# A change to a kernel

A Trainium2 kernel in raw Bass. Each change is traced through the code before it is run; then its result is given, and at the end why.

## The inputs

The reference program's inputs, by name, type and shape:

~~~text
x: float32 [4, 1024, 256]
ctx_1024: float32 [4, 77, 256]
mask_Bx1xS2_bf1: bool [4, 1, 77]
L0_attn_gamma: float32 [256]
L0_attn_w_qkv: float32 [3072, 256]
L0_attn_w_out: float32 [256, 1024]
L0_xattn_Wk: float32 [256, 256]
L0_xattn_bk: float32 [256]
L0_xattn_Wv: float32 [256, 256]
L0_xattn_bv: float32 [256]
L0_xattn_Wq: float32 [256, 256]
L0_xattn_bq: float32 [256]
L0_xattn_Wo: float32 [256, 256]
L0_xattn_bo: float32 [256]
L0_ffn_norm1_w: float32 [256]
L0_ffn_norm2_w: float32 [256]
L0_ffn_Wq: float32 [256, 256]
L0_ffn_Wdkv: float32 [128, 256]
L0_ffn_Wuk: float32 [256, 128]
L0_ffn_Wuv: float32 [256, 128]
L0_ffn_Wo: float32 [256, 256]
L0_ffn_ln_g: float32 [128]
L0_ffn_ln_b: float32 [128]
L0_ffn_gate_w: float32 [4, 256]
L0_ffn_gate_b: float32 [4]
L0_ffn_W1: float32 [4, 1024, 256]
L0_ffn_b1: float32 [4, 1024]
L0_ffn_W2: float32 [4, 256, 1024]
L0_ffn_b2: float32 [4, 256]
~~~

## The kernel

This version passes the check below. Parts that the changes do not touch are left out, as marked.

~~~python
from contextlib import ExitStack
import numpy as np
import concourse.bass as bass
from concourse import mybir
F32 = mybir.dt.float32
BF16 = mybir.dt.bfloat16
I32 = mybir.dt.int32
U32 = mybir.dt.uint32
U8 = mybir.dt.uint8
U16 = mybir.dt.uint16
ALU = mybir.AluOpType
ACT = mybir.ActivationFunctionType
AX = mybir.AxisListType
P = 128
BATCH, T, D = 4, 1024, 256
NT = T // P
KT = D // P
BANK = 512
HEADS, HD = 8, 128
XHEADS, XHD, CTX = 16, 16, 77
# ... lines 21 to 24 left out
EXPERTS, HID = 4, 1024
ROW_TILES = BATCH * NT
MOE_TILES = ROW_TILES + EXPERTS - 1
HK = HID // P
MASKED = -3.0e38
LIST = BATCH * T + P
# ... lines 31 to 33 left out
TURN_SELF, TURN_CROSS, TURN_CROSS_OUT, TURN_LATENT, TURN_NEXT, TURN_LATENT_OUT, TURN_GATE = range(7)
TURNS = 6
PROJ_SELF, PROJ_CROSS, PROJ_LATENT = range(3)
PROJS = 3
NORM_SELF, NORM_CROSS, NORM_LATENT, NORM_KV, NORM_NEXT, NORM_GATE = range(6)
NORMS = 5
HALF = NT // 2
# ... lines 41 to 53 left out
WIDE = 12
CHUNK_BANKS = (0, 1, 2, 6)
# ... lines 56 to 85 left out
def plan_banks():
    taken = {chunk_count(s, TURN_LEAD): chunk_count(s, TAKE_LEAD) + 1 for s in range(CHUNKS)}
    taken |= {turn_count(u, TURN_LEAD): turn_count(u, TAKE_LEAD) + 1 for u in range(len(UNITS))}
    banks, needs, last = [], [], {}
    for m in range(MAX_SLOTS):
        bank = m % 7 if m < WIDE else CHUNK_BANKS[m % 4]
        banks.append(bank)
        needs.append(taken[last[bank]] if bank in last else None)
        last[bank] = m
# ... lines 95 to 108 left out
class Count:
    def __init__(self, base=0):
        self.base, self.n = base, 0
    def __call__(self, more=1):
        self.n += more
        return self.base + self.n
DVE_STEPS, POOL_STEPS, ROUTE_STEPS = 52, 28, 16
def decoder_block(nc, d):
    with ExitStack() as ctx:
        def sb(name, shape, dt=F32):
            return ctx.enter_context(nc.sbuf_tensor(name, shape, dt))
# ... lines 120 to 127 stand in the diff
        ones_f = sb("ones_f", [1, P])
        gamma = sb("gamma", [P, KT])
        norm1 = sb("norm1", [P, KT])
# ... lines 131 to 136 left out
        gate_b = sb("gate_b", [P, EXPERTS])
# ... lines 138 to 146 left out
        xw_v = sb("xw_v", [P, KT, D])
        xw_o = sb("xw_o", [P, KT, D])
        mw_qd = sb("mw_qd", [P, KT, D + LAT])
# ... lines 150 to 156 stand in the diff
            (head_rows, "head_rows"), (rope_q, "rope_q"), (rope_k, "rope_k"), (tile_at, "tile_at"), (list_at, "list_at"),
            (pad_id, "pad_id"),
            (w_out, "w_out"), (xw_q, "xw_q"), (xw_k, "xw_k"), (xw_v, "xw_v"), (xw_o, "xw_o"),
            (mw_qd, "mw_qd"), (mw_kv, "mw_kv"), (mw_o, "mw_o"), (w_gate, "w_gate"),
        ]
        SCATTERS = 16 * NT
        FIRST_CONSTS, CONSTS = 16 * len(first_consts), 16 * (len(consts) + 1)
# ... lines 164 to 168 left out
        rows = sb("rows", [P, NT, D])
# ... lines 170 to 173 left out
        scale = sb("scale", [P, NT])
        scale2 = sb("scale2", [P, NT])
# ... lines 176 to 181 stand in the diff
        c_eps6 = sb("c_eps6", [P, NT])
        c_nhalf = sb("c_nhalf", [P, NT])
# ... lines 184 to 186 left out
        logits = sb("logits", [P, NT, EXPERTS])
        list_end = sb("list_end", [P, EXPERTS])
# ... lines 189 to 197 left out
        neg_max = sb("neg_max", [P, 2, NT])
# ... lines 199 to 261 left out
        late_t = r(KT, T)
        best = r(NT)
        onehot = r(NT, EXPERTS)
        onehot_b = r(NT, EXPERTS, dt=BF16)
        cum = [r(NT, EXPERTS) for _ in range(2)]
        dest_f = r(NT)
        dest = r(NT, dt=U32)
# ... lines 269 to 293 left out
        ps = ctx.enter_context(nc.psum_tensor("ps", [P, 8, BANK], F32))
# ... lines 295 to 306 left out
        turn_done = sem("turn_done")
        turn_taken = sem("turn_taken")
        qk_done = sem("qk_done")
        qk_taken = sem("qk_taken")
        v_done = sem("v_done")
# ... lines 312 to 317 stand in the diff
        pt_done = sem("pt_done")
        pt_taken = sem("pt_taken")
# ... lines 320 to 322 left out
        proj_added = sem("proj_added")
# ... lines 324 to 361 left out
        gate_done = sem("gate_done")
        zeros_out = sem("zeros_out")
        moe_w_in = sem("moe_w_in")
        counts_ready = sem("counts_ready")
        counts_done = sem("counts_done")
        route_step = sem("route_step")
        route_ready = sem("route_ready")
# ... lines 369 to 388 left out
        def _(sp):
# ... lines 390 to 403 left out
            sp.dma_start(d["out"][BATCH * T:BATCH * T + 2 * P, :].rearrange("(a p) n -> p a n", p=P),
                         xp[:, 0:1, :].to_broadcast([P, 2, D])).then_inc(zeros_out, 16)
            def batch_io(b, next_row):
# ... lines 407 to 412 left out
                sp.wait_ge(proj_added, b * (PROJS * NT) + NT)
                load_rows(next_row)
                sp.wait_ge(turn_done, b * (4 * TURNS) + 4 * TURN_NEXT + 4)
# ... lines 416 to 420 left out
            sp.wait_ge(mout_taken, BATCH * 4 * NG)
            sp.wait_ge(turn_taken, (BATCH - 1) * (4 * TURNS) + 4 * TURN_NEXT + 4)
# ... lines 423 to 432 left out
            sp.wait_ge(rows_scattered, SCATTERS * BATCH)
# ... lines 434 to 442 left out
            sp.wait_ge(lists_done, BATCH + 1)
# ... lines 444 to 457 left out
        def _(pool):
# ... lines 459 to 462 left out
            nc.gpsimd.memset(ones_b[:], 1.0).then_inc(consts_made, 1)
# ... lines 464 to 470 left out
            def part(tile, half):
# ... lines 472 to 475 left out
            def self_scales(step, b, use, halves=range(2)):
                for h in halves:
# ... lines 478 to 484 left out
                    nc.gpsimd.tensor_scalar(u, v, float(D) ** 0.5, 1e-12, ALU.mult, ALU.max).then_inc(pool_step, 1)
# ... lines 486 to 488 left out
                    nc.gpsimd.tensor_tensor(part(scale, h), u, part(c_root, h), ALU.mult).then_inc(scales_ready, 1)
            def layer_scales(step, b, use):
                for h in range(2):
                    pool.wait_ge(stats_ready, norm_count(b, use, h))
                    combine(step, part(tmp1, h), part(mv[:, :, 1], h), part(c_eps5, h), ALU.add)
                    nc.gpsimd.tensor_tensor(part(scale, h), part(tmp1, h), part(c_nhalf, h), ALU.pow).then_inc(scales_ready, 1)
            first = Count()
            self_scales(first, 0, NORM_SELF)
            for b in range(0, BATCH):
# ... lines 498 to 500 left out
                pool.wait_ge(rows_ready, b * (TURNS * NT) + (TURN_CROSS + 1) * NT)
                nc.gpsimd.tensor_tensor(xres, xres, bo[:].unsqueeze(1).to_broadcast([P, NT, D]), ALU.add).then_inc(bo_added, 1)
                for h in range(2):
                    var, u, v = part(mv[:, :, 1], h), part(tmp1, h), part(tmp2, h)
                    pool.wait_ge(stats_ready, norm_count(b, NORM_LATENT, h))
                    nc.gpsimd.tensor_scalar(v, var, 1.0 + 1e-6, 1e-6 * 1e-5, ALU.mult, ALU.add).then_inc(pool_step, 1)
                    pool.wait_ge(pool_step, step())
                    nc.gpsimd.tensor_tensor(part(scale2, h), v, part(c_nhalf, h), ALU.pow).then_inc(scales_ready, 1)
                    combine(step, u, var, part(c_eps5, h), ALU.add)
                    nc.gpsimd.tensor_tensor(part(scale, h), u, part(c_nhalf, h), ALU.pow).then_inc(xp_scaled, 1)
                pool.wait_ge(rows_ready, b * (TURNS * NT) + (TURN_LATENT + 1) * NT)
# ... lines 512 to 529 left out
                for h in range(2):
# ... lines 531 to 535 left out
                    nc.gpsimd.tensor_tensor(part(scale, h), u, part(c_nhalf, h), ALU.pow).then_inc(scales_ready, 1)
                assert step.n == POOL_STEPS, ("POOL_STEPS", step.n)
                pool.wait_ge(route_ready, b + 1)
                nc.gpsimd.tensor_tensor(pool_pause[:], c_half[:], c_half[:], ALU.add)
                place = [bass.IndirectOffsetOnAxis(ap=dest[:, t:t + 1], axis=0) for t in range(NT)]
                if b < BATCH - 1:
                    for t in range(NT):
                        pool.wait_ge(max_done, (b + 1) * (HEADS * NT) + SCATTER_AT[t])
                        nc.gpsimd.indirect_dma_start(d["sorted_rows"], place[t], rows[:, t, :], None).then_inc(rows_scattered, 16)
                        nc.gpsimd.indirect_dma_start(d["sorted_res"], place[t], xres_ids[:, t, :], None).then_inc(res_scattered, 16)
                else:
                    for t in range(NT):
                        nc.gpsimd.indirect_dma_start(d["sorted_rows"], place[t], rows[:, t, :], None).then_inc(rows_scattered, 16)
# ... lines 549 to 570 left out
        def _(act):
            act.wait_ge(first_in, FIRST_CONSTS)
            def turn_copy(b, use, dst, vec):
                for n in range(2):
                    for kt in range(KT):
                        i = KT * n + kt
                        act.wait_ge(turn_done, b * (4 * TURNS) + 4 * use + i + 1)
                        nc.scalar.activation(dst[:, kt, n * BANK:(n + 1) * BANK], ps[:, 4 + i, :], ACT.Copy,
                                             scale=vec[:, kt:kt + 1] if vec is not None else 1.0).then_inc(turn_taken, 1)
            turn_copy(0, TURN_SELF, turned_t, gamma)
            for b in range(0, BATCH):
                def take_qkv(h, par, qk=range(4), v=range(2)):
                    for i in qk:
# ... lines 584 to 590 stand in the diff
                                             ps[:, 4 + (4 + i) % 3, :], ACT.Copy).then_inc(v_taken, 1)
                def take_probs(h, part):
                    for u in range((12 * part) // 8, (12 * (part + 1)) // 8):
                        g, kb = (0, u) if u < 4 else (1, u - 4)
                        lo = max(kb - 4 * g, 0) * P
                        act.wait_ge(pt_done, b * (HEADS * 12) + h * 12 + u + 1)
                        if u >= 4:
                            act.wait_ge(pv_done, b * (HEADS * 12) + h * 12 + u - 3)
# ... lines 599 to 604 stand in the diff
                            take_probs(before, t)
                        n = (t + 1) * P
                        buf = 2 * (t % 2)
# ... lines 608 to 614 stand in the diff
                for i in range(0, HEADS // 2 - 1):
                    for u in range(2):
                        self_exps(i * 2 + u + 1, (u + 1) % 2, i * 2 + u)
                        take_qkv(i * 2 + u + 2, u % 2)
                self_exps(HEADS - 1, (HEADS - 1) % 2, HEADS - 2)
                for part in range(8):
                    take_probs(HEADS - 1, part)
                act.wait_ge(consts_in, CONSTS)
                turn_copy(b, TURN_CROSS, turned_t, None)
# ... lines 624 to 631 left out
                for n in range(2):
                    act.wait_ge(lat_turned, b * 2 + n + 1)
                    nc.scalar.activation(lat_t[:, n * BANK:(n + 1) * BANK], ps[:, 6 + n, :], ACT.Identity,
                                         scale=lat_gb[:, 0:1], bias=lat_gb[:, 1:2]).then_inc(lat_taken, 1)
# ... lines 636 to 663 left out
                for n in range(ITEMS + 2):
                    if n < ITEMS:
                        item_exps(n)
                    if n >= 2 and n - 1 in FIRST_ITEM:
# ... lines 668 to 674 stand in the diff
            def take_h(j, par):
                act.wait_ge(eh_done, j * 2 + 1)
                for k in range(4):
                    nc.scalar.activation(h_t[par][:, k, :], ps[:, 1 + 2 * par, k * P:(k + 1) * P], ACT.Relu,
                                         bias=b1_now[par][:, k:k + 1]).then_inc(eh_act, 1)
# ... lines 680 to 686 left out
        def _(pe):
            pe.wait_ge(first_in, FIRST_CONSTS)
            pe.wait_ge(consts_made, MADE)
            def keep_warm(count, bank, width=2):
                for _ in range(count):
                    nc.tensor.matmul(ps[:, bank, 0:width * D], ident[:], w_out[:, 0:width, :].rearrange("p a n -> p (a n)"),
# ... lines 693 to 699 stand in the diff
                for t in range(4 * n, 4 * n + 4):
                    pe.wait_ge(rows_ready, b * (TURNS * NT) + use * NT + t + 1)
                    for kt in range(KT):
                        last = nc.tensor.transpose(ps[:, 4 + KT * n + kt, (t % 4) * P:(t % 4 + 1) * P],
                                                   src[:, t, kt * P:(kt + 1) * P], ident[:])
                        if t % 4 == 3:
                            last.then_inc(turn_done, 1)
# ... lines 707 to 712 stand in the diff
                def turn(use):
                    turn_rows(b, use, rows)
                def turned(use, n):
                    pe.wait_ge(turn_taken, b * (4 * TURNS) + 4 * use + KT * (n + 1))
                def project(use, lhs, rhs, bias=None, turn_use=None):
                    for t in range(NT):
                        if turn_use is not None and t % HALF == 0:
                            turned(turn_use, t // HALF)
                        if t >= 4:
                            pe.wait_ge(proj_added, b * (PROJS * NT) + use * NT + t - 3)
# ... lines 723 to 729 left out
                def project_q(h, par, which=range(4)):
                    for i in which:
                        if i == 3:
                            pe.wait_ge(qk_taken, b * (4 * HEADS) + h * 4 + 1)
# ... lines 734 to 739 left out
                def project_v(h, par, which=range(2)):
                    for i in which:
                        pe.wait_ge(qk_taken, b * (4 * HEADS) + h * 4 + i + 2)
                        for t in range(4):
                            for kt in range(KT):
                                last = nc.tensor.matmul(ps[:, 4 + (4 + i) % 3, t * P:(t + 1) * P],
                                                        turned_t[:, kt, (4 * i + t) * P:(4 * i + t + 1) * P],
                                                        w_head[par][:, kt, 2 * HD:3 * HD],
                                                        start=(kt == 0), stop=(kt == KT - 1))
                        last.then_inc(v_done, 1)
                def scores(h, par, t):
                    n = (t + 1) * P
                    buf = 2 * (t % 2)
                    if t == 0:
                        pe.wait_ge(qk_taken, b * (4 * HEADS) + h * 4 + 4)
                    if not isinstance(h, int) or h * NT + t >= 2:
# ... lines 756 to 767 stand in the diff
                    g, kb = BLOCKS[u]
                    t0 = max(kb, 4 * g)
# ... lines 770 to 772 left out
                    for t in range(t0, 4 * g + 4):
                        last = nc.tensor.transpose(ps[:, 4 + u % 2, (t - 4 * g) * P:(t - 4 * g + 1) * P],
                                                   probs[par][:, TRI[t] + kb * P:TRI[t] + (kb + 1) * P], ident[:])
                    last.then_inc(pt_done, 1)
                def use_probs(h, par, u):
# ... lines 778 to 782 left out
                    nc.tensor.matmul(ps[:, 6 + g, lo:BANK], v_rows[par][:, kb, :], probs_t[u % 4][:, lo:BANK],
                                     start=(kb == 0), stop=True, skip_group_check=True).then_inc(pv_done, 1)
                def products(h, par, part):
                    for u in range((12 * part) // 8, (12 * (part + 1)) // 8):
# ... lines 787 to 789 left out
                    if part == 7:
                        use_probs(h, par, 11)
                def wait_weights(h_pairs, slot):
                    pe.wait_ge(w_in[slot], b * (16 * HEADS // 2) + 16 * h_pairs + 16)
# ... lines 794 to 809 stand in the diff
                        par = (u + 1) % 2
                        for t in range(NT):
# ... lines 812 to 898 left out
                def back(turn_use, src, taken, count):
                    pe.wait_ge(taken, count)
                    for t in range(NT):
                        if t >= 4:
                            pe.wait_ge(rows_ready, b * (TURNS * NT) + turn_use * NT + t - 3)
# ... lines 904 to 1059 left out
                        item_products(n, kb)
                turn_rows(b, TURN_NEXT, self_rows)
                back(TURN_LATENT_OUT, mout_t, mout_taken, b * (NG * 4) + NG * 4)
# ... lines 1063 to 1082 stand in the diff
                return pe.value_load(tile_ei[0:1, bass.ds(j, 1)], min_val=0, max_val=EXPERTS - 1)
            def turn_x(slot, landed):
                pe.wait_ge(ex_in[slot], landed)
                for kt in range(KT):
                    last = nc.tensor.transpose(ps[:, 0, kt * P:(kt + 1) * P], xs_in[slot][:, kt * P:(kt + 1) * P], ident[:])
# ... lines 1088 to 1128 left out
        def _(dve):
# ... lines 1130 to 1137 left out
            def row_stats(step, src, half):
                for t in range(HALF * half, HALF * (half + 1)):
                    last = nc.vector.bn_stats(stats[:, t, :], src[:, t, :])
                finish_stats(step, last, half)
            def normed_rows(b, use, half, src, dst, by, done):
                dve.wait_ge(scales_ready, norm_count(b, use, half))
                for t in range(HALF * half, HALF * (half + 1)):
                    nc.vector.tensor_scalar(dst[:, t, :], src[:, t, :], mv[:, t, 0:1], by[:, t:t + 1],
                                            ALU.subtract, ALU.mult).then_inc(done, 1)
            def self_norm(step, b, use):
                for h in range(2):
# ... lines 1149 to 1154 stand in the diff
            dve.wait_ge(consts_in, CONSTS)
            nc.vector.tensor_copy(list_end[:], list_at[:]).then_inc(dve_step, 1)
            dve.wait_ge(dve_step, first())
            for b in range(0, BATCH):
                step = Count(b * DVE_STEPS + first.n)
                def add_projection(use, src, dst, norm_rows):
                    count = b * (PROJS * NT) + use * NT
                    for t in range(NT):
                        dve.wait_ge(proj_done, count + t + 1)
                        nc.vector.tensor_tensor(dst[:, t, :], src[:, t, :], ps[:, t % 4, 0:D], ALU.add).then_inc(proj_added, 1)
                        if t % HALF >= 1:
                            dve.wait_ge(proj_added, count + t)
                            nc.vector.bn_stats(stats[:, t - 1, :], dst[:, t - 1, :])
                        if t % HALF == HALF - 1:
                            dve.wait_ge(proj_added, count + t + 1)
                            finish_stats(step, nc.vector.bn_stats(stats[:, t, :], dst[:, t, :]), t // HALF)
                        if t == HALF + 1:
                            norm_rows(0)
                    norm_rows(1)
                def tile_max(h, par, t):
# ... lines 1175 to 1183 stand in the diff
                def tile_norm(h, par, t):
                    n = (t + 1) * P
                    dve.wait_ge(inv_done, b * (HEADS * NT) + h * NT + t + 1)
                    nc.vector.tensor_scalar(probs[par][:, TRI[t]:TRI[t] + n], probs[par][:, TRI[t]:TRI[t] + n],
                                            inv_sum[:, par, t:t + 1], None, ALU.mult).then_inc(probs_done, 1)
                def take_out(h, g):
                    dve.wait_ge(pv_done, b * (HEADS * 12) + h * 12 + (4 if g == 0 else 12))
                    dve.wait_ge(consts_made, MADE)
                    nc.vector.tensor_copy(attn_t[:, h, g * BANK:(g + 1) * BANK] if isinstance(h, int) else
                                          attn_t[:, bass.ds(h, 1), g * BANK:(g + 1) * BANK].rearrange("p o n -> p (o n)"),
                                          ps[:, 6 + g, :]).then_inc(out_taken, 1)
                def head(h, par, before):
                    for t in range(NT):
                        tile_max(h, par, t)
# ... lines 1198 to 1209 stand in the diff
                        head(i * 2 + u + 1, (u + 1) % 2, i * 2 + u)
                masked = Count(b * 9)
# ... lines 1212 to 1215 left out
                nc.vector.tensor_scalar(drop, keep, -1.0, 1.0, ALU.mult, ALU.add)
                nc.vector.tensor_reduce(keep_part[:], keep, AX.X, ALU.add).then_inc(mask_step, 1)
                nc.vector.tensor_scalar(bv_kept, bv[:], keep_col[:], None, ALU.mult)
                nc.vector.tensor_copy(xv[:, :, XHD:XHD + 1], keep_col[:].unsqueeze(1).to_broadcast([CTX, XHEADS, 1])).then_inc(mask_step, 1)
# ... lines 1220 to 1223 left out
                for m in range(KT):
                    dve.wait_ge(xkv_done, b * 3 + m + 1)
                    nc.vector.scalar_tensor_tensor(xk_kept[:, m, :], ps[:, m, 0:CTX], bk[:, m:m + 1], keep,
                                                   ALU.add, ALU.mult).then_inc(xkv_taken, 1)
                dve.wait_ge(xkv_done, b * 3 + 3)
                nc.vector.scalar_tensor_tensor(xv[:, :, 0:XHD], ps[0:CTX, 2, 0:D].rearrange("p (h e) -> p h e", h=XHEADS), keep_col[:],
                                               bv_kept.rearrange("p (h e) -> p h e", h=XHEADS), ALU.mult, ALU.add).then_inc(xkv_taken, 1)
                take_out(HEADS - 1, 0)
                dve.wait_ge(xkv_taken, b * 3 + 2)
                nc.vector.tensor_reduce(xk_mean[:], xk_kept, AX.X, ALU.add).then_inc(mask_step, 1)
                take_out(HEADS - 1, 1)
                dve.wait_ge(mask_step, masked())
                nc.vector.tensor_scalar(xk_mean[:], xk_mean[:], keep_part[:], None, ALU.mult).then_inc(mask_step, 1)
                dve.wait_ge(mask_step, masked())
                for m in range(KT):
                    nc.vector.scalar_tensor_tensor(xk_kept[:, m, :], drop, xk_mean[:, m:m + 1], xk_kept[:, m, :],
                                                   ALU.mult, ALU.add).then_inc(mask_step, 1)
                dve.wait_ge(mask_step, masked(2))
                for i in range(2):
                    nc.vector.tensor_scalar(xk_blocks[:, :, i, :], xk_kept, head_rows[:, i:i + 1], None,
                                            ALU.mult).then_inc(xk_made, 1)
                dve.wait_ge(lists_done, b + 1)
                nc.vector.tensor_scalar(xres_ids[:, :, D:D + 2], xres_ids[:, :, D:D + 2], float(T), None, ALU.add).then_inc(dve_step, 1)
# ... lines 1247 to 1249 left out
                for i in range(4):
                    n, m = divmod(i, KT)
                    dve.wait_ge(xq_done, b * 4 + i + 1)
                    nc.vector.tensor_scalar(xq_t[:, m, n * BANK:(n + 1) * BANK], ps[:, i, :], bq[:, m:m + 1],
                                            float(XHD) ** -0.5, ALU.add, ALU.mult).then_inc(xq_taken, 1)
                def cross_out(c, j):
                    dve.wait_ge(xpv_done, b * (2 * NG) + NG * c + j + 1)
                    nc.vector.tensor_copy(xout_t[:, j, c * BANK:(c + 1) * BANK], ps[:, 6 + j % 2, :]).then_inc(xpv_taken, 1)
                for t in range(NT):
# ... lines 1259 to 1261 left out
                    nc.vector.tensor_reduce(neg, s4, AX.X, ALU.max, negate=True).then_inc(xneg_done, 1)
# ... lines 1263 to 1265 left out
                    nc.vector.tensor_tensor(xs[t % 2].rearrange("p (s h) c -> p s h c", s=NG), s4,
                                            neg.unsqueeze(3).to_broadcast([P, NG, GROUP, CTX]), ALU.add).then_inc(xs_taken, 1)
# ... lines 1268 to 1272 left out
                def back_rows(use, inv):
                    def heads(t):
                        return ps[:, t % 4, :].rearrange("p (h e) -> p h e", e=SLOT)
                    for t in range(NT + 1):
# ... lines 1277 to 1279 left out
                        if t >= 1:
                            dve.wait_ge(dve_step, step())
                            nc.vector.tensor_tensor(rows[:, t - 1, :].rearrange("p (h e) -> p h e", e=XHD), heads(t - 1)[:, :, 0:XHD],
                                                    inv[:, t - 1, :].unsqueeze(2).to_broadcast([P, XHEADS, XHD]),
                                                    ALU.mult).then_inc(rows_ready, 1)
# ... lines 1285 to 1290 left out
                nc.vector.tensor_copy(xp_norm[:, 1, :], scale[:]).then_inc(dve_step, 1)
                dve.wait_ge(dve_step, step())
                def rope(dst, bank, table, i):
# ... lines 1294 to 1298 left out
                    nc.vector.tensor_tensor(y, x, cos, ALU.mult).then_inc(dve_step, 1)
                    for a in range(2):
                        sin = table[:, 2 * i:2 * i + 2, MHD + a * half:MHD + (a + 1) * half].unsqueeze(2).to_broadcast(
                            [P, 2, MHEADS, half])
                        nc.vector.tensor_tensor(u[:, :, :, a * half:(a + 1) * half], x[:, :, :, (1 - a) * half:(2 - a) * half], sin,
                                                ALU.mult).then_inc(dve_step, 1)
                def roped(dst, i, turned, taken):
                    dve.wait_ge(dve_step, turned)
# ... lines 1307 to 1315 left out
                for slots, banks, table, done, taken, free in (
                        (q_slots, (2, 3, 4, 5), rope_q, mq_done, mq_taken, None),
                        (k_slots, K_BANK, rope_k, mk_done, mk_taken, mq_taken)):
                    for i in range(NT // 2):
# ... lines 1320 to 1325 left out
                        turned = step(3)
# ... lines 1327 to 1329 left out
                def max_chunk(s):
# ... lines 1331 to 1334 left out
                    for t, c in pieces:
                        n = cols_of(t, c)
                        part = max_part[:, t - HALF, j:j + 1] if t >= HALF else None
# ... lines 1338 to 1340 left out
                        if c < t // 4:
                            last = nc.vector.tensor_reduce(part, scores, AX.X, ALU.max)
                        else:
# ... lines 1344 to 1350 stand in the diff
                def take_max(u):
                    g, q = UNITS[u]
# ... lines 1353 to 1357 left out
                for s in range(CHUNKS):
# ... lines 1359 to 1365 left out
                    if s in XP_AFTER:
                        t = XP_AFTER.index(s)
                        dve.wait_ge(zeros_out, 16)
                        nc.vector.tensor_scalar(xp[:, t, :], xres[:, t, :], xp_norm[:, 0, t:t + 1], xp_norm[:, 1, t:t + 1],
                                                ALU.subtract, ALU.mult)
                take_max(len(UNITS) - 1)
                for h in range(2):
                    normed_rows(b, NORM_NEXT, h, xin, self_rows, scale, rows_ready)
                back_rows(1, minv)
                def gate_rows(h):
                    dve.wait_ge(scales_ready, norm_count(b, NORM_GATE, h))
                    for t in range(HALF * h, HALF * (h + 1)):
                        nc.vector.scalar_tensor_tensor(rows[:, t, :], xp[:, t, :], scale[:, t:t + 1], norm2[:], ALU.mult,
                                                       ALU.mult).then_inc(rows_ready, 1)
# ... lines 1380 to 1435 stand in the diff
                nc.vector.tensor_scalar(pad_row[:, D + i:D + i + 1], pad_id[:], float(BATCH * T + i * P), None, ALU.add).then_inc(table_step, 1)
            nc.vector.tensor_tensor(e_count, list_end[:], list_at[:], ALU.subtract).then_inc(table_step, 1)
            nc.vector.tensor_copy(pad_rowi, list_end[:]).then_inc(table_step, 1)
            dve.wait_ge(table_step, table(5))
            nc.vector.tensor_tensor(e_more, tile_at[:, 0:ROW_TILES].unsqueeze(1).to_broadcast([P, EXPERTS, ROW_TILES]),
                                    e_count.unsqueeze(2).to_broadcast([P, EXPERTS, ROW_TILES]), ALU.is_lt).then_inc(table_step, 1)
            dve.wait_ge(table_step, table())
            nc.vector.tensor_reduce(e_tiles, e_more, AX.X, ALU.add).then_inc(table_step, 1)
            nc.vector.memset(e_start, 0.0).then_inc(table_step, 1)
            dve.wait_ge(table_step, table(2))
            nc.vector.tensor_scalar(e_tiles, e_tiles, float(P), None, ALU.mult).then_inc(table_step, 1)
# ... lines 1447 to 1457 left out
            nc.vector.tensor_tensor(tile_place, tile_at[:].unsqueeze(1).to_broadcast(all_e), e_start.unsqueeze(2).to_broadcast(all_e),
                                    ALU.subtract).then_inc(table_step, 1)
            nc.vector.tensor_scalar(tile_list, tile_e, float(LIST), None, ALU.mult).then_inc(table_step, 1)
            dve.wait_ge(table_step, table(3))
            nc.vector.tensor_tensor(tile_of, tile_list.unsqueeze(1).to_broadcast(all_e), list_at[:].unsqueeze(2).to_broadcast(all_e),
                                    ALU.is_equal).then_inc(table_step, 1)
            nc.vector.tensor_tensor(tile_place, tile_place, e_count.unsqueeze(2).to_broadcast(all_e), ALU.min).then_inc(table_step, 1)
            dve.wait_ge(table_step, table(2))
            nc.vector.tensor_tensor(tile_place, tile_place, list_at[:].unsqueeze(2).to_broadcast(all_e), ALU.add).then_inc(table_step, 1)
            dve.wait_ge(table_step, table())
            nc.vector.tensor_tensor(tile_place, tile_place, tile_of, ALU.mult).then_inc(table_step, 1)
            dve.wait_ge(table_step, table())
            nc.vector.tensor_reduce(tile_row, tile_place.rearrange("p e j -> p j e"), AX.X, ALU.add).then_inc(table_step, 1)
# ... lines 1471 to 1517 left out
def arrange(x, ctx_1024, mask_Bx1xS2_bf1, L0_attn_gamma, L0_attn_w_qkv, L0_attn_w_out, L0_xattn_Wk, L0_xattn_bk,
# ... lines 1519 to 1521 left out
    def bf16_bits(a):
        return (np.ascontiguousarray(a, np.float32).view(np.uint32) >> 16).astype(np.uint16)
# ... lines 1524 to 1526 left out
    a = {
# ... lines 1528 to 1535 left out
        "bv": np.tile(L0_xattn_bv[places], (CTX, 1)),
        "bo": np.tile(L0_xattn_bo, (P, 1)),
        "norm2": np.tile(L0_ffn_norm2_w, (P, 1)),
        "gate_b": np.tile(L0_ffn_gate_b, (P, 1)),
# ... lines 1540 to 1548 left out
        "mw_kv": np.concatenate([L0_ffn_Wuk, L0_ffn_Wuv]).T,
        "mw_o": by_partition(L0_ffn_Wo.T),
        "w_gate": by_partition(L0_ffn_gate_w.T),
# ... lines 1552 to 1555 left out
    freq = (1.0 / np.float32(10000.0) ** (np.arange(half, dtype=np.float32) / np.float32(half))).astype(np.float32)
    ang = np.arange(T, dtype=np.float32)[:, None] * freq[None, :]
    sin, cos = np.sin(ang), np.cos(ang)
    table = np.concatenate([cos, cos, -sin, sin], 1).astype(np.float32).reshape(NT, P, 2 * MHD).transpose(1, 0, 2)
# ... lines 1560 to 1568 stand in the diff
        "rope_k": table,
        "tile_at": np.tile(np.arange(MOE_TILES, dtype=np.float32) * P, (P, 1)),
        "list_at": np.tile(np.arange(EXPERTS, dtype=np.float32) * LIST, (P, 1)),
        "pad_id": np.arange(P, dtype=np.float32)[:, None],
        "row_ids": np.repeat(np.arange(T, dtype=np.float32).reshape(NT, P).T[:, :, None] - T, 2, 2),
    }
    return {k: np.ascontiguousarray(v) for k, v in a.items()}
def kernel(**inputs):
    import concourse.bacc as bacc
    from concourse.bass_utils import run_bass_kernel_spmd
    arrays = arrange(**{k: np.asarray(v) for k, v in inputs.items()})
# ... lines 1580 to 1588 left out
~~~

## The check

Each version is built for the chip and then run in the instruction-level simulator with its race detector on. The run must end, and the outputs must be finite and agree with the reference within bounds. A version can fail by a data race, a semaphore race, a deadlock, NaN or inf, wrong values, a read of memory that it has not written, or a refusal by the build. The simulator fills memory that was never written with NaN and refuses most reads of bytes that still belong to an earlier tile. The race detector takes semaphore waits and drains, with what follows from them, as order. Queue order serves between TensorE's matmuls and transposes, except in the row-tile case below; on another engine it does not order a compute instruction's write after an earlier compute instruction's read, whatever the distance. It also counts as data races, when nothing orders them, two engines on one PSUM bank and 32-partition quadrant, reads included; two matmuls from different row tiles of one tiling mode into one bank and quadrant; and two Pool instructions in which different Q7 cores both read or both write the same 16 partitions, the cores being counted from each operand's start partition. A wait on an engine's compute instruction covers its earlier compute instructions. Most reads of SBUF or PSUM bytes last written under another tensor's name are refused, padding included.

## Change 1, to the kernel above

~~~diff
--- before.py
+++ after.py
@@ -120,8 +120,6 @@
         def sem(name):
             return ctx.enter_context(nc.semaphore(name))
         ident = sb("ident", [P, P])
-        ident_b = sb("ident_b", [P, P], BF16)
-        causal_b = sb("causal_b", [P, P], BF16)
         causal_wide = sb("causal_wide", [P, BANK])
         before_b = sb("before_b", [P, P], BF16)
         ones_b = sb("ones_b", [P, P], BF16)
@@ -150,7 +148,7 @@
         mw_kv = sb("mw_kv", [P, 2 * D])
         mw_o = sb("mw_o", [P, KT, D])
         w_gate = sb("w_gate", [P, KT, EXPERTS])
-        first_consts = [(ident, "ident"), (gamma, "gamma"), (ident_b, "ident_b"), (causal_b, "causal_b")]
+        first_consts = [(ident, "ident"), (gamma, "gamma")]
         consts = [
             (causal_wide, "causal_wide"), (before_b, "before_b"), (norm1, "norm1"), (lat_gb, "lat_gb"), (bq, "bq"),
             (bk, "bk"), (bv, "bv"), (bo, "bo"), (norm2, "norm2"), (gate_b, "gate_b"),
@@ -176,6 +174,7 @@
         tmp1 = sb("tmp1", [P, NT])
         tmp2 = sb("tmp2", [P, NT])
         pause = sb("pause", [P, 1])
+        low_part = sb("low_part", [P, 2])
         pool_pause = sb("pool_pause", [P, NT])
         lists_pause = sb("lists_pause", [P, NT])
         c_eps5 = sb("c_eps5", [P, NT])
@@ -312,6 +311,7 @@
         v_taken = sem("v_taken")
         scores_done = sem("scores_done")
         max_done = sem("max_done")
+        low_done = sem("low_done")
         exp_done = sem("exp_done")
         inv_done = sem("inv_done")
         probs_done = sem("probs_done")
@@ -584,7 +584,7 @@
                         act.wait_ge(qk_done, b * (4 * HEADS) + h * 4 + i + 1)
                         dst = (q_t if i < 2 else k_t)[par][:, (i % 2) * BANK:(i % 2 + 1) * BANK]
                         nc.scalar.activation(dst, ps[:, 4 + i % 3, :], ACT.Copy,
-                                             scale=float(HD) ** -0.5 if i < 2 else 1.0).then_inc(qk_taken, 1)
+                                             scale=-float(HD) ** -0.5 if i < 2 else 1.0).then_inc(qk_taken, 1)
                     for i in v:
                         act.wait_ge(v_done, b * (2 * HEADS) + h * 2 + i + 1)
                         nc.scalar.activation(v_rows[par][:, 4 * i:4 * i + 4, :].rearrange("p t e -> p (t e)"),
@@ -599,6 +599,8 @@
                         nc.scalar.activation(probs_t[u % 4][:, lo:BANK], ps[:, 4 + u % 2, lo:BANK], ACT.Copy).then_inc(pt_taken, 1)
                 def self_exps(h, par, before):
                     for t in range(NT):
+                        if before is None and t == 2 and b > 0:
+                            turn_copy(b - 1, TURN_GATE, late_t, None)
                         if before is None and t >= 2:
                             take_qkv(h + 1, 1 - par, [t - 2] if t < 6 else [], [t - 6] if t >= 6 else [])
                         if before is not None:
@@ -608,7 +610,7 @@
                         act.wait_ge(max_done, b * (HEADS * NT) + h * NT + t + 1)
                         nc.scalar.activation(probs[par][:, TRI[t]:TRI[t] + n],
                                              ps[:, buf:buf + 2, :].rearrange("p a n -> p (a n)")[:, 0:n], ACT.Exp,
-                                             bias=neg_max[:, par, t:t + 1],
+                                             bias=neg_max[:, par, t:t + 1], scale=-1.0,
                                              accum_out=row_sum[:, par, t:t + 1]).then_inc(exp_done, 1)
                 take_qkv(0, 0)
                 self_exps(0, 0, None)
@@ -668,7 +670,7 @@
                         unit_out(n - 2)
                 turn_copy(b, TURN_NEXT, turned_t, gamma)
                 turn_copy(b, TURN_LATENT_OUT, late_t, None)
-                turn_copy(b, TURN_GATE, late_t, None)
+            turn_copy(BATCH - 1, TURN_GATE, late_t, None)
             def take_x(j, par):
                 act.wait_ge(ex_turned, j + 1)
                 nc.scalar.activation(xs_t[par].rearrange("p a n -> p (a n)"), ps[:, 0, 0:KT * P], ACT.Copy).then_inc(ex_taken, 1)
@@ -693,7 +695,7 @@
                                      start=True, stop=True)
             WAITS = {TURN_CROSS: 3, TURN_LATENT: 5, TURN_GATE: 1}
             def turn_half(b, use, src, n):
-                if n == 1 and use in WAITS:
+                if n == 1 and use in WAITS and (use != TURN_GATE or b == BATCH - 1):
                     keep_warm(WAITS[use], 7)
                 if use == TURN_NEXT and n == 1:
                     pe.wait_ge(mout_taken, b * (NG * 4) + NG * 4)
@@ -707,6 +709,20 @@
             def turn_rows(b, use, src):
                 for n in range(2):
                     turn_half(b, use, src, n)
+            def gate_half(b, bank, n):
+                pe.wait_ge(turn_taken, b * (4 * TURNS) + 4 * TURN_GATE + KT * (n + 1))
+                for t in range(HALF * n, HALF * (n + 1)):
+                    for kt in range(KT):
+                        last = nc.tensor.matmul(ps[:, bank, t * EXPERTS:(t + 1) * EXPERTS], late_t[:, kt, t * P:(t + 1) * P],
+                                                w_gate[:, kt, :], start=(kt == 0), stop=(kt == KT - 1))
+                if n == 1:
+                    last.then_inc(gate_done, 1)
+            def count_rows(b):
+                pe.wait_ge(counts_ready, b + 1)
+                oh = onehot_b.rearrange("p t e -> p (t e)")
+                nc.tensor.matmul(ps[:, 7, 0:NT * EXPERTS], before_b[:], oh, start=True, stop=True)
+                nc.tensor.matmul(ps[:, 7, NT * EXPERTS:2 * NT * EXPERTS], ones_b[:], oh, start=True, stop=True,
+                                 skip_group_check=True).then_inc(counts_done, 1)
             turn_rows(0, TURN_SELF, self_rows)
             pe.wait_ge(turn_taken, 4 * TURN_SELF + 4)
             for b in range(0, BATCH):
@@ -756,12 +772,8 @@
                         pe.wait_ge(exp_done, b * (HEADS * NT) + h * NT + t - 1)
                     for c in range(0, n, BANK):
                         m = min(BANK, n - c)
-                        diag = c + m == n
                         last = nc.tensor.matmul(ps[:, buf + c // BANK, 0:m], q_t[par][:, t * P:(t + 1) * P],
                                                 k_t[par][:, c:c + m], start=True, stop=True)
-                        if diag:
-                            last = nc.tensor.matmul(ps[:, buf + c // BANK, m - P:m], ident_b[:], causal_b[:],
-                                                    start=False, stop=True, skip_group_check=True)
                     last.then_inc(scores_done, 1)
                 BLOCKS = [(0, kb) for kb in range(4)] + [(1, kb) for kb in range(8)]
                 def turn_probs(h, par, u):
@@ -794,16 +806,29 @@
                 wait_weights(0, 0)
                 project_q(0, 0)
                 project_v(0, 0)
+                if b > 0:
+                    pe.wait_ge(proj_added, b * (PROJS * NT))
                 scores(0, 0, 0)
                 scores(0, 0, 1)
                 wait_weights(0, 1)
                 pe.wait_ge(v_taken, b * (2 * HEADS) + 2)
+                if b > 0:
+                    turn_rows(b - 1, TURN_GATE, rows)
+                    pe.wait_ge(turn_taken, (b - 1) * (4 * TURNS) + 4 * TURN_GATE + 1)
                 for t in range(2, NT):
                     if t < 6:
                         project_q(1, 1, [t - 2])
                     else:
                         project_v(1, 1, [t - 6])
                     scores(0, 0, t)
+                    if b > 0 and t == 2:
+                        pe.wait_ge(turn_taken, (b - 1) * (4 * TURNS) + 4 * TURN_GATE + 4)
+                        gate_half(b - 1, 7, 0)
+                        gate_half(b - 1, 7, 1)
+                    if b > 0 and t == 4:
+                        count_rows(b - 1)
+                if b > 0:
+                    pe.wait_ge(route_ready, b)
                 for i in range(0, HEADS // 2 - 1):
                     for u in range(2):
                         h = i * 2 + u + 1
@@ -1063,20 +1088,11 @@
                 turned(TURN_NEXT, 1)
                 turn(TURN_LATENT_OUT)
                 project(PROJ_LATENT, [late_t[:, k, :] for k in range(KT)], [mw_o[:, k, :] for k in range(KT)], None, TURN_LATENT_OUT)
-                for t in range(NT):
-                    if t % HALF == 0:
-                        turn_half(b, TURN_GATE, rows, t // HALF)
-                        turned(TURN_GATE, t // HALF)
-                    for kt in range(KT):
-                        last = nc.tensor.matmul(ps[:, 0, t * EXPERTS:(t + 1) * EXPERTS], late_t[:, kt, t * P:(t + 1) * P],
-                                                w_gate[:, kt, :], start=(kt == 0), stop=(kt == KT - 1))
-                last.then_inc(gate_done, 1)
-                keep_warm(2, 6)
-                pe.wait_ge(counts_ready, b + 1)
-                oh = onehot_b.rearrange("p t e -> p (t e)")
-                nc.tensor.matmul(ps[:, 7, 0:NT * EXPERTS], before_b[:], oh, start=True, stop=True)
-                nc.tensor.matmul(ps[:, 7, NT * EXPERTS:2 * NT * EXPERTS], ones_b[:], oh, start=True, stop=True,
-                                 skip_group_check=True).then_inc(counts_done, 1)
+            for n in range(2):
+                turn_half(BATCH - 1, TURN_GATE, rows, n)
+                gate_half(BATCH - 1, 0, n)
+            keep_warm(2, 6)
+            count_rows(BATCH - 1)
             pe.wait_ge(tables_ready, 1)
             pe.wait_ge(moe_w_in, 64)
             def expert_of(j):
@@ -1149,6 +1165,56 @@
                     row_stats(step, xin, h)
                 for h in range(2):
                     normed_rows(b, use, h, xin, self_rows, scale, rows_ready)
+            def route_logits(b, bank, route):
+                dve.wait_ge(gate_done, b + 1)
+                nc.vector.tensor_tensor(logits[:], ps[:, bank, 0:NT * EXPERTS].rearrange("p (t e) -> p t e", t=NT),
+                                        gate_b[:].unsqueeze(1).to_broadcast([P, NT, EXPERTS]), ALU.add).then_inc(route_step, 1)
+                dve.wait_ge(route_step, route())
+                nc.vector.tensor_reduce(best, logits[:], AX.X, ALU.max).then_inc(route_step, 1)
+                dve.wait_ge(route_step, route())
+                nc.vector.tensor_tensor(logits[:], logits[:], best.unsqueeze(2).to_broadcast([P, NT, EXPERTS]),
+                                        ALU.is_equal).then_inc(route_step, 1)
+                dve.wait_ge(route_step, route())
+                nc.vector.memset(pause[:], 0.0)
+                nc.vector.tensor_copy(onehot[:, :, 0], logits[:, :, 0])
+                nc.vector.tensor_copy(best, logits[:, :, 0]).then_inc(route_step, 1)
+                dve.wait_ge(route_step, route())
+                for e in range(1, EXPERTS):
+                    nc.vector.tensor_tensor(onehot[:, :, e], logits[:, :, e], best, ALU.is_gt)
+                    nc.vector.tensor_tensor(best, best, logits[:, :, e], ALU.max).then_inc(route_step, 1)
+                    dve.wait_ge(route_step, route())
+                nc.vector.memset(pause[:], 0.0)
+                nc.vector.tensor_copy(onehot_b, onehot).then_inc(counts_ready, 1)
+            def route_places(b, route):
+                dve.wait_ge(counts_done, b + 1)
+                before = ps[:, 7, 0:NT * EXPERTS].rearrange("p (t e) -> p t e", t=NT)
+                counts = ps[:, 7, NT * EXPERTS:2 * NT * EXPERTS].rearrange("p (t e) -> p t e", t=NT)
+                nc.vector.memset(pause[:], 0.0)
+                nc.vector.tensor_copy(cum[0], counts).then_inc(route_step, 1)
+                dve.wait_ge(route_step, route())
+                cur, shift = 0, 1
+                while shift < NT:
+                    nc.vector.memset(pause[:], 0.0)
+                    nc.vector.tensor_copy(cum[1 - cur][:, 0:shift, :], cum[cur][:, 0:shift, :])
+                    nc.vector.tensor_tensor(cum[1 - cur][:, shift:, :], cum[cur][:, shift:, :], cum[cur][:, 0:NT - shift, :],
+                                            ALU.add).then_inc(route_step, 1)
+                    dve.wait_ge(route_step, route())
+                    cur, shift = 1 - cur, 2 * shift
+                total, other = cum[cur], cum[1 - cur]
+                nc.vector.tensor_tensor(other, total, counts, ALU.subtract).then_inc(route_step, 1)
+                dve.wait_ge(route_step, route())
+                nc.vector.tensor_tensor(other, other, before, ALU.add).then_inc(route_step, 1)
+                dve.wait_ge(route_step, route())
+                nc.vector.tensor_tensor(other, other, list_end[:].unsqueeze(1).to_broadcast([P, NT, EXPERTS]), ALU.add).then_inc(route_step, 1)
+                dve.wait_ge(route_step, route())
+                nc.vector.tensor_tensor(other, other, onehot, ALU.mult)
+                nc.vector.tensor_tensor(list_end[:], list_end[:], total[:, NT - 1, :], ALU.add).then_inc(route_step, 1)
+                dve.wait_ge(route_step, route())
+                nc.vector.tensor_reduce(dest_f, other, AX.X, ALU.add).then_inc(route_step, 1)
+                dve.wait_ge(route_step, route())
+                nc.vector.memset(pause[:], 0.0)
+                nc.vector.tensor_copy(dest, dest_f).then_inc(route_ready, 1)
+                assert route.n == ROUTE_STEPS, ("ROUTE_STEPS", route.n)
             first = Count()
             dve.wait_ge(x_in, 16)
             self_norm(first, 0, NORM_SELF)
@@ -1175,9 +1241,14 @@
                     n = (t + 1) * P
                     buf = 2 * (t % 2)
                     dve.wait_ge(scores_done, b * (HEADS * NT) + h * NT + t + 1)
-                    nc.vector.tensor_reduce(neg_max[:, par, t:t + 1],
-                                            ps[:, buf:buf + 2, :].rearrange("p a n -> p (a n)")[:, 0:n],
-                                            AX.X, ALU.max, negate=True).then_inc(max_done, 1)
+                    if t >= HALF:
+                        nc.vector.tensor_reduce(low_part[:, t % 2:t % 2 + 1], ps[:, buf, :], AX.X, ALU.min).then_inc(low_done, 1)
+                        dve.wait_ge(low_done, b * (HEADS * HALF) + h * HALF + t - HALF + 1)
+                        n -= BANK
+                        buf += 1
+                    nc.vector.tensor_tensor_reduce(ps[:, buf, 0:n], ps[:, buf, 0:n], causal_wide[:, BANK - n:BANK], 1.0,
+                                                   low_part[:, t % 2:t % 2 + 1] if t >= HALF else -MASKED, ALU.add, ALU.min,
+                                                   neg_max[:, par, t:t + 1]).then_inc(max_done, 1)
                 def tile_inv(h, par, t):
                     dve.wait_ge(exp_done, b * (HEADS * NT) + h * NT + t + 1)
                     nc.vector.reciprocal(inv_sum[:, par, t:t + 1], row_sum[:, par, t:t + 1]).then_inc(inv_done, 1)
@@ -1198,12 +1269,17 @@
                         if t > 0:
                             tile_inv(h, par, t - 1)
                             tile_norm(h, par, t - 1)
+                        if before is None and b > 0 and t == 2:
+                            route_logits(b - 1, 7, route)
+                        if before is None and b > 0 and t == 4:
+                            route_places(b - 1, route)
                         if before is not None and t == 5:
                             take_out(before, 0)
                     tile_inv(h, par, NT - 1)
                     tile_norm(h, par, NT - 1)
                     if before is not None:
                         take_out(before, 1)
+                route = Count((b - 1) * ROUTE_STEPS)
                 head(0, 0, None)
                 for i in range(0, HEADS // 2 - 1):
                     for u in range(2):
@@ -1344,7 +1420,7 @@
                             if s >= 2:
                                 dve.wait_ge(ms_taken, b * MAX_SLOTS + chunk_count(s - 2, TAKE_LEAD) + 1)
                             last = nc.vector.tensor_tensor_reduce(max_junk[s % 2][:, at:at + n], scores, causal_wide[:, BANK - n:BANK], 1.0,
-                                                                  part if c == 1 else MASKED, ALU.add, ALU.max,
+                                                                  part if c == 1 else MASKED, ALU.subtract, ALU.max,
                                                                   max_stack[:, unit_of(FIRST_CHUNK, s) % 2, t % 2, j, 0:1])
                         at += n
                     last.then_inc(ms_taken, 1)
@@ -1380,56 +1456,10 @@
                 add_projection(PROJ_LATENT, xp, xp, gate_rows)
                 for t in range(NT):
                     nc.vector.tensor_tensor(xres[:, t, :], xres[:, t, :], xp[:, t, :], ALU.add)
-                route = Count(b * ROUTE_STEPS)
-                dve.wait_ge(gate_done, b + 1)
-                nc.vector.tensor_tensor(logits[:], ps[:, 0, 0:NT * EXPERTS].rearrange("p (t e) -> p t e", t=NT),
-                                        gate_b[:].unsqueeze(1).to_broadcast([P, NT, EXPERTS]), ALU.add).then_inc(route_step, 1)
-                dve.wait_ge(route_step, route())
-                nc.vector.tensor_reduce(best, logits[:], AX.X, ALU.max).then_inc(route_step, 1)
-                dve.wait_ge(route_step, route())
-                nc.vector.tensor_tensor(logits[:], logits[:], best.unsqueeze(2).to_broadcast([P, NT, EXPERTS]),
-                                        ALU.is_equal).then_inc(route_step, 1)
-                dve.wait_ge(route_step, route())
-                nc.vector.memset(pause[:], 0.0)
-                nc.vector.tensor_copy(onehot[:, :, 0], logits[:, :, 0])
-                nc.vector.tensor_copy(best, logits[:, :, 0]).then_inc(route_step, 1)
-                dve.wait_ge(route_step, route())
-                for e in range(1, EXPERTS):
-                    nc.vector.tensor_tensor(onehot[:, :, e], logits[:, :, e], best, ALU.is_gt)
-                    nc.vector.tensor_tensor(best, best, logits[:, :, e], ALU.max).then_inc(route_step, 1)
-                    dve.wait_ge(route_step, route())
-                nc.vector.memset(pause[:], 0.0)
-                nc.vector.tensor_copy(onehot_b, onehot).then_inc(counts_ready, 1)
-                dve.wait_ge(counts_done, b + 1)
-                before = ps[:, 7, 0:NT * EXPERTS].rearrange("p (t e) -> p t e", t=NT)
-                counts = ps[:, 7, NT * EXPERTS:2 * NT * EXPERTS].rearrange("p (t e) -> p t e", t=NT)
-                nc.vector.memset(pause[:], 0.0)
-                nc.vector.tensor_copy(cum[0], counts).then_inc(route_step, 1)
-                dve.wait_ge(route_step, route())
-                cur, shift = 0, 1
-                while shift < NT:
-                    nc.vector.memset(pause[:], 0.0)
-                    nc.vector.tensor_copy(cum[1 - cur][:, 0:shift, :], cum[cur][:, 0:shift, :])
-                    nc.vector.tensor_tensor(cum[1 - cur][:, shift:, :], cum[cur][:, shift:, :], cum[cur][:, 0:NT - shift, :],
-                                            ALU.add).then_inc(route_step, 1)
-                    dve.wait_ge(route_step, route())
-                    cur, shift = 1 - cur, 2 * shift
-                total, other = cum[cur], cum[1 - cur]
-                nc.vector.tensor_tensor(other, total, counts, ALU.subtract).then_inc(route_step, 1)
-                dve.wait_ge(route_step, route())
-                nc.vector.tensor_tensor(other, other, before, ALU.add).then_inc(route_step, 1)
-                dve.wait_ge(route_step, route())
-                nc.vector.tensor_tensor(other, other, list_end[:].unsqueeze(1).to_broadcast([P, NT, EXPERTS]), ALU.add).then_inc(route_step, 1)
-                dve.wait_ge(route_step, route())
-                nc.vector.tensor_tensor(other, other, onehot, ALU.mult)
-                nc.vector.tensor_tensor(list_end[:], list_end[:], total[:, NT - 1, :], ALU.add).then_inc(route_step, 1)
-                dve.wait_ge(route_step, route())
-                nc.vector.tensor_reduce(dest_f, other, AX.X, ALU.add).then_inc(route_step, 1)
-                dve.wait_ge(route_step, route())
-                nc.vector.memset(pause[:], 0.0)
-                nc.vector.tensor_copy(dest, dest_f).then_inc(route_ready, 1)
                 assert step.n == DVE_STEPS, ("DVE_STEPS", step.n)
-                assert route.n == ROUTE_STEPS, ("ROUTE_STEPS", route.n)
+            route = Count((BATCH - 1) * ROUTE_STEPS)
+            route_logits(BATCH - 1, 0, route)
+            route_places(BATCH - 1, route)
             table = Count()
             nc.vector.memset(pad_row[:, 0:D], 0.0).then_inc(table_step, 1)
             for i in range(2):
@@ -1560,9 +1590,7 @@
     upper = np.triu(np.full((P, P), MASKED, np.float32), 1)
     a |= {
         "ident": np.eye(P, dtype=np.float32),
-        "ident_b": bf16_bits(np.eye(P)),
-        "causal_b": bf16_bits(upper),
-        "causal_wide": np.concatenate([np.zeros((P, BANK - P), np.float32), upper], 1),
+        "causal_wide": np.concatenate([np.zeros((P, BANK - P), np.float32), -upper], 1),
         "before_b": bf16_bits(np.triu(np.ones((P, P)), 1)),
         "head_rows": np.tile(np.kron(np.eye(2, dtype=np.float32), np.ones((XHD, 1), np.float32)), (NG, 1)),
         "rope_q": table * np.float32(MHD ** -0.5),
~~~

### Trace

1. Hunks in order.
- `ident_b` and `causal_b` go, along with their DMAs. `low_part` [P,2] and `low_done` come in.
- Q is scaled by `-float(HD) ** -0.5`, and Exp gets `scale=-1.0`.
- ACT's TURN_GATE copy for batch b-1 moves into head 0 of batch b, at t=2. The last batch keeps its copy after the loop.
- PE gains `gate_half` and `count_rows`. The gate of b-1 uses bank 7 inside head 0; the last gate uses bank 0. The mask matmul goes. Waits on `proj_added` and `route_ready` come in.
- DVE gains `route_logits` and `route_places`. `tile_max` becomes an in-place PSUM `tensor_tensor_reduce`.
- `causal_wide` changes sign, and the latent chunk maximum changes ADD to SUBTRACT.

2. Constants. `FIRST_CONSTS` is `16 * len(first_consts)`, now 32, and follows the list. DVE reads `causal_wide` in head 0 of batch 0, and `dve.wait_ge(consts_in, CONSTS)` stands before the batch loop. SBUF loses 512 bytes per partition and gains 8 plus padding. Whether a hidden line still names `ident_b` cannot be seen.

3. Arithmetic. Python parses `-float(HD) ** -0.5` as -(128 ** -0.5), so PSUM holds -s. `-upper` is +3e38 above the diagonal and -0.0 elsewhere.
- At t=0, n=128: `causal_wide[:, 384:512]` is the triangle, the seed is `-MASKED` = 3e38, and the minimum of -s is -max(s).
- Exp computes exp(-(-s + mask) + neg_max) = exp(s - mask - max), zero where masked.
- At t=3, n=512: the whole table, with its triangle on the last 128 columns.
- At t=4, buf=0: bank 0 is reduced whole into `low_part[:,0]`, then n=128 on bank 1 with the triangle.
- At t=7: n=512 on bank 3.
No overflow arises, since 3e38 plus a modest score is below the fp32 maximum. The latent chunk computes score - 3e38 with its maximum seeded by -3e38, which equals the old sum.

4. Operands of the new reduce: one PSUM input, one SBUF input, fp32 output to PSUM. The Trainium skill's page "PSUM — Partial Sum Buffer" allows VectorE one PSUM tensor input and 4-byte writes. A pointer seed was already used by the chunk maximum (`part if c == 1`). The next matmul into that bank has `start=True`, so bits left over do not matter.

5. Is `low_part` read before it lands? The reduce increments `low_done`, and DVE waits b*32 + h*4 + t-3: 1 for h=0, t=4; 4 for t=7; 5 for h=1, t=4. These match one increment per tile. Is it overwritten too early? Slot 0, read at t=4, is rewritten at t=6. Between them `tile_inv(4)` at t=5 waits `exp_done`, and that Exp waited for the `max_done` of tile 4. This chain orders the write after the read. The same chain covers t=6 to the next head's t=4.

6. Score banks. DVE writes in place, ACT reads after `max_done`, and PE rewrites the pair after `exp_done` h*8+t-1, which covers tile t-2. At batch entry, tiles 0 and 1 lack that wait, but banks 0 to 3 last held PROJ_LATENT. `pe.wait_ge(proj_added, b * (PROJS * NT))` is 24 for b=1, every add of batch 0. That closes it.

7. Banks 4 to 7 on entry at b=1. `project_q(0, 0)` writes banks 4, 5, 6, 4. The last users are the TURN_LATENT_OUT transposes, and `project` called `turned(..., 1)`, which waits all four copies. Then `turn_rows(0, TURN_GATE, rows)` writes banks 4 to 7, after the `v_taken` wait of 18; ACT takes q and k before v, so banks 4, 5, 6 are free. TURN_GATE=6 and TURNS=6, so its slots are counts 25 to 28, the otherwise unused SELF slot of batch 1. Its rows wait is 48+t+1, and `gate_rows` supplies those counts.

8. Bank 4 is reused by `project_q(1, 1, [0])` after `turn_taken` 25. At t=2 PE waits 28 before `gate_half` writes bank 7, and before t=3 uses bank 5. Head 0 has no products, so bank 7 holds nothing else. `route_logits` reads it; `count_rows` overwrites it after `counts_ready`, which follows that read through the `route_step` waits. `use_probs` comes after `pe.wait_ge(route_ready, b)`, hence after `route_places` has read `before` and `counts`.

9. Can the new waits form a cycle?
- ACT does Exps 0 and 1, then copies the gate turns. PE issued those after scores 0 and 1, needing `v_taken`, `wait_weights(0, 1)` and the rows wait, whose counts `gate_rows` supplies.
- PE then does q projection 0 and scores 2 (`exp_done` 1), waits 28, runs the gate and raises `gate_done`.
- DVE at t=2 has already issued max 2, inverse 1 and norm 1, so Exp 2 is not held by routing.
- PE scores 4 needs Exp 2, available. `count_rows` needs `counts_ready` from DVE t=2.
- DVE reaches `route_places` after max 4, whose scores precede `count_rows` on PE.
- Pool waits `route_ready`, while nothing printed in head 0 waits for Pool.
No cycle appears.

10. Step count: the logits part makes 7 calls; the places part makes 1, then 3 for shifts 1, 2, 4, then 5 more: 16. The base is (b-1)*16, and 48 for the last. `DVE_STEPS` did not include routing. `Count(-16)` at b=0 is never called.

11. Buffers living longer. `rows` is read by the gate transposes in batch b, and the next visible DVE rewrite of `rows` is in cross attention, after later PE signals. `late_t` is rewritten by ACT after `turn_done` of transposes queued behind the PROJ_LATENT matmuls. `dest` is rewritten only on the later route of the next batch; previous scatters still precede it through the cross phase.

12. Arena aliasing. `late_t`, `onehot`, `cum` and `dest` come from `r(...)`, and the layout is left out. In the passing code `dest` already survived into the next batch's heads, because Pool scattered there on `SCATTER_AT`. First q, k and v copies could also overlap the old DVE routing. But Exps 0 and 1 formerly came after routing, so `probs` sharing bytes with `late_t` or `cum` is not excluded by printed lines.

13. ACT may now write `q_t[0]` while DVE still adds PROJ_LATENT rows 4 to 7 from `xp`. In batch 0 the `xp` bytes feed the zeros DMA, awaited only by `dve.wait_ge(zeros_out, 16)` far after the q copies. This speaks against `xp` sharing with `q_t`.

14. Tail. `turn_half`, `gate_half` on bank 0, `keep_warm(2, 6)` and `count_rows` follow the old order. Rows 0 to 3 become ready after add 5, so bank 0's last add (t=4) precedes the gate matmul. `xres` adds precede `route_ready` on DVE, and a wait on it covers them.

15. Weighing. No printed line yields a fault. The riskiest new access is the gate and count use of bank 7 within head 0, closed by `pe.wait_ge(turn_taken, ... + 4)` before it and `pe.wait_ge(route_ready, b)` after it. The residual risk is unseen arena sharing, which would appear as a data race. The forecast is a pass.

Verdict before the run: it passes the check (chance of passing: 74 in 100).

### Result

The version passed the check. It also gave the right result on a Trainium2 chip.

## Why change 1 passed

A near version failed with a data race:

~~~text
PsumBankConflict: PSUM bank conflict (core 0): PE WRITE(ps) and the earlier Activation READ(ps) both use PSUM bank 7, partitions 0-31, and nothing orders them: the earlier instruction is Activation instruction #474 and engine PE is only synchronized with Activation instructions through #472.
Prior Instruction I-2440 : ACT Activation wait:S[turn_done]>=28 out=[dt.float32@arena_set+28672:[[29400, 128], [1, 512]]] in=[dt.float32@ps_set+3584:[[4096, 128], [1, 512]], 0, 1, 0] func=ActivationFunctionType.Copy  update:S[turn_taken]++1
[cut]
~~~

From that version to this one:

~~~diff
--- before.py
+++ after.py
@@ -823,4 +823,5 @@
                     scores(0, 0, t)
                     if b > 0 and t == 2:
+                        pe.wait_ge(turn_taken, (b - 1) * (4 * TURNS) + 4 * TURN_GATE + 4)
                         gate_half(b - 1, 7, 0)
                         gate_half(b - 1, 7, 1)
~~~

In batch 1, `turn_rows(b - 1, TURN_GATE, rows)` transposes into banks 4 to 7, and ACT copies them out as `turn_taken` 25, 26, 27 and 28. The fourth copy reads bank 7. `gate_half(b - 1, 7, 0)` writes that same bank, but its own wait is `KT * (n + 1)` past 24. With KT = 2 and n = 0 this is 26, enough for its half of `late_t` but not for the bank. The line `pe.wait_ge(turn_taken, (b - 1) * (4 * TURNS) + 4 * TURN_GATE + 4)` makes PE wait for 28 first.

The near version lacks only that line. Its message names the ACT copy with `wait:S[turn_done]>=28` as #474, reading ps bank 7, and says PE is synchronized only through #472. Two copies short matches 26 against 28. The PE write is likely the first matmul of `gate_half`, since the message does not name its instruction.

The rule comes from the message and the PSUM page of the Trainium skill: TensorE and ScalarE may not be on one bank and quadrant at once. The last batch did not need the line, because its gate writes bank 0. Later, `pe.wait_ge(route_ready, b)` keeps bank 7 until DVE has read the counts.

The trace in hindsight. The forecast was right. Step 8 decided it: PE waits for 28 before `gate_half` writes bank 7, and step 15 names that access and line as the riskiest. It does not say that `gate_half` alone waits only for 26, which is what the near version exposes. Recounted: gate turns 25 to 28, `v_taken` 18, `proj_added` 24, `low_done` 1, 4 and 5, and 7 + 9 = 16 route steps. Steps 11 to 13 rested partly on left-out lines: the `r(...)` layout, and the order of the next writes to `rows` and `dest`. The pass settles the arena doubt of step 12 for the simulator, and likewise any hidden use of `ident_b` in step 2. The chip run gave the right result.

To carry over. When matmuls move to a PSUM bank that another engine has just been copying from, check that the wait covers the last copy out of that bank, and not only the copies that produce the matmul's operands.
